# A change to a kernel

A Trainium2 kernel in Tile for eight cores. Each change is traced through the code before it is run; then its result is given, and at the end why.

## The inputs

From the reference program:

~~~python
kernel_name = 'mk_decoder_postln_d1_seqx_r4_27f9b8'
~~~

The reference program's inputs, by name, type and shape, before any split over the cores:

~~~text
x: bfloat16 [2, 1024, 256]
ctx_1024: bfloat16 [2, 77, 256]
L0_attn_Wq: bfloat16 [256, 1024]
L0_attn_Wk: bfloat16 [256, 1024]
L0_attn_Wv: bfloat16 [256, 1024]
L0_attn_Wo: bfloat16 [1024, 256]
L0_attn_bo: bfloat16 [256]
L0_xattn_w_q: bfloat16 [256, 1024]
L0_xattn_w_k: bfloat16 [256, 1024]
L0_xattn_w_v: bfloat16 [256, 1024]
L0_xattn_w_o: bfloat16 [1024, 256]
L0_ffn_w_r: bfloat16 [256, 1]
L0_ffn_b_r: bfloat16 [1]
L0_ffn_W1: bfloat16 [256, 1024]
L0_ffn_b1: bfloat16 [1024]
L0_ffn_W2: bfloat16 [1024, 256]
L0_ffn_b2: bfloat16 [256]
~~~

## The kernel

This version passes the check below.

~~~python
import numpy as np
from concourse import mybir
import concourse.bass as bass
from concourse.masks import make_identity
AF = mybir.ActivationFunctionType
ALU = mybir.AluOpType
BF = mybir.dt.bfloat16
F32 = mybir.dt.float32
F16 = mybir.dt.float16
GROUPS = [list(range(8))]
AX = ("core_a", "core_b", "hbm")
EPS = 1e-5
def input_shard_spec():
    return {
        "L0_attn_Wq": (None, AX),
        "L0_attn_Wk": (None, AX),
        "L0_attn_Wv": (None, AX),
        "L0_xattn_w_k": (None, AX),
        "L0_xattn_w_v": (None, AX),
    }
def _rope_tables():
    d = np.arange(128) % 64
    freq = 1.0 / 10000.0 ** ((d // 2) * 2 / 64.0)
    ang = freq[:, None] * np.arange(1024)[None, :]
    cos = np.cos(ang)
    sin = np.sin(ang) * np.where(d % 2 == 0, -1.0, 1.0)[:, None]
    t = np.stack([cos.reshape(128, 2, 512), sin.reshape(128, 2, 512)], axis=2)
    return np.ascontiguousarray(t.astype(np.float16))
def _interleave(main, filler, per_step):
    done = False
    for k, _ in enumerate(main):
        for _ in range(per_step(k)):
            if not done:
                done = next(filler, "end") == "end"
    for _ in filler:
        pass
def kernel(tc, ins, outs):
    nc = tc.nc
    out = outs[0]
    x, ctx = ins["x"], ins["ctx_1024"]
    rope_d = nc.inline_tensor(_rope_tables(), name="rope_tables")
    pid = nc.sync.partition_id()
    with (
        tc.sbuf_pool(name="const", bufs=1) as cp,
        tc.sbuf_pool(name="work", bufs=2) as wp,
        tc.sbuf_pool(name="pp", bufs=4) as pp,
        tc.psum_pool(name="psS", bufs=2) as psS,
        tc.psum_pool(name="psO", bufs=2) as psO,
        tc.psum_pool(name="psM", bufs=2) as psM,
    ):
        def ld(shape, src, name, dt=BF, eng=None):
            t = cp.tile(shape, dt, name=name)
            (eng or nc.sync).dma_start(out=t[:], in_=src)
            return t
        def mm(o, l, r, start=True, stop=True, **k):
            nc.tensor.matmul(o, lhsT=l, rhs=r, start=start, stop=stop, **k)
        def mtile(shape, dt=F32):
            return psM.tile(shape, dt, name="m", tag="m")
        def otile(shape, dt=F32):
            return psO.tile(shape, dt, name="o", tag="o")
        def stile(shape, dt=F32):
            return psS.tile(shape, dt, name="s", tag="s")
        ones = cp.tile([128, 128], BF, name="ones")
        nc.gpsimd.memset(ones[:], 1.0)
        idb = cp.tile([128, 128], BF, name="idb")
        nc.gpsimd.affine_select(out=idb[:], in_=ones[:], pattern=[[1, 128]], compare_op=ALU.is_equal,
                                fill=0.0, base=0, channel_multiplier=-1)
        warm = cp.tile([128, 512], BF, name="warm")
        nc.vector.memset(warm[:], 0.0)
        wps = stile([128, 512])
        for _ in range(7):
            mm(wps[:], warm[:, 0:128], warm[:])
        xt = cp.tile([128, 8, 256], BF, name="xt")
        def ldx(h):
            nc.sync.dma_start(
                out=xt[:, 4 * h:4 * h + 4, :],
                in_=x[0, 512 * h:512 * h + 512, :].rearrange("(n p) c -> p n c", p=128))
        def cols(name):
            return ins[name].rearrange("(c p) n -> p c n", p=128)
        ldx(0)
        wk = ld([128, 2, 128], cols("L0_attn_Wk"), "wk", eng=nc.scalar)
        wq = ld([128, 2, 128], cols("L0_attn_Wq"), "wq", eng=nc.scalar)
        rope0 = ld([128, 2, 512], rope_d[:, 0], "rope0", F16)
        ldx(1)
        wv = ld([128, 2, 128], cols("L0_attn_Wv"), "wv")
        xo = cp.tile([128, 2, 256], BF, name="xo")
        nc.sync.dma_start(out=xo[:], in_=x[:, bass.ds(pid * 128, 128), :].rearrange("b p c -> p b c"))
        rope1 = ld([128, 2, 512], rope_d[:, 1], "rope1", F16)
        rope = [rope0, rope1]
        ctx_t = ld([77, 2, 256], ctx.rearrange("b s c -> s b c"), "ctx_t")
        wk2 = ld([128, 2, 128], cols("L0_xattn_w_k"), "wk2")
        wv2 = ld([128, 2, 128], cols("L0_xattn_w_v"), "wv2")
        wo = ld([128, 8, 256], cols("L0_attn_Wo"), "wo")
        bor = ld([1, 256], ins["L0_attn_bo"][:].unsqueeze(0), "bor")
        wq2 = ld([128, 2, 1024], cols("L0_xattn_w_q"), "wq2")
        wo2 = ld([128, 8, 256], cols("L0_xattn_w_o"), "wo2")
        wr_bc = ld([128, 256], ins["L0_ffn_w_r"].rearrange("d o -> (d o)").partition_broadcast(128), "wr_bc")
        br_bc = ld([128, 1], ins["L0_ffn_b_r"][:].partition_broadcast(128), "br_bc")
        b1r = ld([1, 1024], ins["L0_ffn_b1"][:].unsqueeze(0), "b1r")
        b2r = ld([1, 256], ins["L0_ffn_b2"][:].unsqueeze(0), "b2r")
        w1 = ld([128, 2, 1024], cols("L0_ffn_W1"), "w1")
        w2 = ld([128, 8, 256], cols("L0_ffn_W2"), "w2")
        mhalf = cp.tile([128, 1], F32, name="mhalf")
        nc.vector.memset(mhalf[:], -0.5)
        def pair_swapped(w, name):
            t = cp.tile([128, 2, 128], BF, name=name)
            a = w[:].rearrange("p c (i two) -> p c i two", two=2)
            d = t[:].rearrange("p c (i two) -> p c i two", two=2)
            nc.vector.tensor_copy(d[:, :, :, 0], a[:, :, :, 1])
            nc.vector.tensor_copy(d[:, :, :, 1], a[:, :, :, 0])
            return t
        wks = pair_swapped(wk, "wks")
        wqs = pair_swapped(wq, "wqs")
        idf = cp.tile([128, 128], F32, name="idf")
        vaug = []
        for b in range(2):
            t = cp.tile([128, 8, 2, 65], BF, name=f"vaug{b}")
            nc.gpsimd.memset(t[:, :, :, 64:65], 1.0)
            vaug.append(t)
        xT = [cp.tile([128, 8, 2, 128], BF, name=f"xT{b}") for b in range(2)]
        QT = [cp.tile([128, 1024], F16, name=f"QT{b}") for b in range(2)]
        KT = [cp.tile([128, 1024], F16, name=f"KT{b}") for b in range(2)]
        OT = [cp.tile([128, 8, 128], BF, name=f"OT{b}") for b in range(2)]
        AT = [cp.tile([128, 8, 128], BF, name=f"AT{b}") for b in range(2)]
        rl = cp.tile([128, 2, 32], F32, name="rl")
        def exchange(dst, src, **pat):
            sem = free_sems.pop(0)
            inc = cc.remote_dma_broadcast_einops(dst[:], src[:], remote_sem=sem, **pat)
            cc.wait_inc(sem, inc, acquire=[dst[:]])
        def xT_local(h):
            for q, copy in enumerate((nc.scalar.copy, nc.vector.tensor_copy)):
                pt = mtile([128, 2, 2, 128], BF)
                for n in range(2):
                    for c in range(2):
                        nc.tensor.transpose(pt[:, n, c, :], xt[:, 4 * h + 2 * q + n, 128 * c:128 * c + 128], idb[:])
                copy(xT[0][:, 4 * h + 2 * q:4 * h + 2 * q + 2], pt[:])
        def xT_shared():
            pt = mtile([128, 2, 128], BF)
            for c in range(2):
                nc.tensor.transpose(pt[:, c, :], xo[:, 1, 128 * c:128 * c + 128], idb[:])
            xs = cp.tile([128, 2, 128], BF, name="xs")
            nc.vector.tensor_copy(xs[:], pt[:])
            exchange(xT[1], xs, repeat="R p c t -> S p R c t")
        def project(b, h):
            hs = slice(512 * h, 512 * h + 512)
            ns = slice(4 * h, 4 * h + 4)
            first = b == 0 and h == 0
            for w, ws, dst in ((wk, wks, KT[b]), (wq, wqs, QT[b])):
                p1 = mtile([128, 512])
                for c in range(2):
                    mm(p1[:], w[:, c, :], xT[b][:, ns, c, :], c == 0, c == 1)
                p2 = mtile([128, 512])
                for c in range(2):
                    mm(p2[:], ws[:, c, :], xT[b][:, ns, c, :], c == 0, c == 1)
                t1 = wp.tile([128, 512], F16, name="t1")
                t2 = wp.tile([128, 512], F16, name="t2")
                if first:
                    qs = wp.tile([128, 512], F16, name="qs")
                    nc.scalar.copy(qs[:], p1[:])
                nc.vector.tensor_tensor(out=t2[:], in0=p2[:], in1=rope[h][:, 1, :], op=ALU.mult)
                nc.vector.tensor_tensor(out=t1[:], in0=qs[:] if first else p1[:], in1=rope[h][:, 0, :], op=ALU.mult)
                (nc.vector if b == 0 else nc.gpsimd).tensor_tensor(out=dst[:, hs], in0=t1[:], in1=t2[:], op=ALU.add)
                yield
            pv = mtile([128, 512])
            for n in range(4):
                for c in range(2):
                    mm(pv[:, 128 * n:128 * n + 128], xT[b][:, 4 * h + n, c, :], wv[:, c, :], c == 0, c == 1)
            (nc.scalar.copy if b == 0 else nc.vector.tensor_copy)(
                vaug[b][:, ns, :, 0:64], pv[:].rearrange("p (n h d) -> p n h d", n=4, h=2))
            yield
        def attention(b):
            seq = [(i, k) for i in range(8) for k in range(i + 1)]
            state = {}
            def scores(g):
                s_ps = stile([128, 2, 4, 128])
                p_sb = pp.tile([128, 2, 4, 128], BF, name="p")
                for j, (i, k) in enumerate(seq[g:g + 4]):
                    for h in range(2):
                        r = slice(64 * h, 64 * h + 64)
                        mm(s_ps[:, h, j, :], KT[b][r, 128 * k:128 * k + 128], QT[b][r, 128 * i:128 * i + 128])
                nc.scalar.activation(p_sb[:], s_ps[:], AF.Exp, scale=0.125)
                for j, (i, k) in enumerate(seq[g:g + 4]):
                    if i == k:
                        nc.gpsimd.affine_select(
                            out=p_sb[:, :, j, :], in_=p_sb[:, :, j, :], pattern=[[0, 2], [1, 128]],
                            compare_op=ALU.is_ge, fill=0.0, base=0, channel_multiplier=-1)
                state[g] = p_sb
            def values(g):
                p_sb = state.pop(g)
                for j, (i, k) in enumerate(seq[g:g + 4]):
                    q = i % 2
                    if k == 0 and q == 0:
                        state["o"] = otile([128, 2, 2, 65])
                    o_ps = state["o"]
                    for h in range(2):
                        mm(o_ps[:, q, h, :], p_sb[:, h, j, :], vaug[b][:, k, h, :],
                           k == 0 and q == 0 and h == 0, k == i, skip_group_check=True)
                    if k == i and q == 1:
                        r = rl[:, b, 2 * i - 2:2 * i + 2].rearrange("p (q h) -> p q h", q=2)
                        nc.vector.reciprocal(r, o_ps[:, :, :, 64])
                        on = wp.tile([128, 2, 2, 64], BF, name="on")
                        nc.vector.tensor_tensor(out=on[:], in0=o_ps[:, :, :, 0:64],
                                                in1=r.unsqueeze(3).to_broadcast([128, 2, 2, 64]), op=ALU.mult)
                        ot = otile([128, 2, 128], BF)
                        for qq in range(2):
                            nc.tensor.transpose(ot[:, qq, :], on[:, qq].rearrange("p h d -> p (h d)"), idb[:])
                        nc.vector.tensor_copy(OT[b][:, i - 1:i + 1, :], ot[:])
            scores(0)
            yield
            for g in range(4, 36, 4):
                scores(g)
                values(g - 4)
                yield
            values(32)
            exchange(AT[b], OT[b], rearrange="R p S f -> S p R f")
            yield
        kT2 = cp.tile([128, 8, 2, 77], BF, name="kT2")
        v2aug = cp.tile([77, 8, 2, 2, 65], BF, name="v2aug")
        def ctx_kv():
            cT = cp.tile([128, 2, 2, 77], BF, name="cT")
            pt = mtile([128, 2, 2, 128], BF)
            for c in range(2):
                for b in range(2):
                    nc.tensor.transpose(pt[:, c, b, 0:77], ctx_t[:, b, 128 * c:128 * c + 128], idb[0:77, 0:77])
            nc.vector.tensor_copy(cT[:], pt[:, :, :, 0:77])
            yield
            p = mtile([128, 2, 77])
            for c in range(2):
                mm(p[:], wk2[:, c, :], cT[:, c], c == 0, c == 1)
            kme = cp.tile([128, 2, 77], BF, name="kme")
            nc.vector.tensor_copy(kme[:], p[:])
            exchange(kT2, kme, repeat="R p b s -> S p R b s")
            yield
            p = mtile([128, 2, 128])
            for b in range(2):
                for c in range(2):
                    mm(p[0:77, b, :], cT[:, c, b, :], wv2[:, c, :], c == 0, c == 1)
            vme = cp.tile([77, 2, 2, 65], BF, name="vme")
            nc.gpsimd.memset(vme[:, :, :, 64:65], 1.0)
            nc.vector.tensor_copy(vme[:, :, :, 0:64], p[0:77].rearrange("p b (h d) -> p b h d", h=2))
            exchange(v2aug, vme, repeat="R p b h d -> S p R b h d")
            yield
        def lt(shape, dt, name, b):
            return wp.tile(shape, dt, name=f"{name}_{b}")
        def ln_stats(r, b):
            st = lt([128, 6], F32, "st", b)
            mv = lt([128, 2], F32, "mv", b)
            ve = lt([128, 1], F32, "ve", b)
            rs = lt([128, 1], F32, "rs", b)
            nc.vector.bn_stats(st[:], r[:])
            nc.vector.bn_aggr(mv[:], st[:])
            nc.vector.tensor_scalar(out=ve[:], in0=mv[:, 1:2], scalar1=EPS, scalar2=None, op0=ALU.add)
            nc.gpsimd.tensor_tensor(out=rs[:], in0=ve[:], in1=mhalf[:], op=ALU.pow)
            return mv[:, 0:1], rs[:]
        def normalize(o, r, mean, rstd):
            nc.vector.tensor_scalar(out=o[:], in0=r[:], scalar1=mean, scalar2=rstd, op0=ALU.subtract, op1=ALU.mult)
        wall = [cp.tile([128, 8, 2], F32, name=f"wall{b}") for b in range(2)]
        og = [cp.tile([128, 8, 256], BF, name=f"og{b}") for b in range(2)]
        def post(b):
            alloc = mtile if b == 0 else stile
            hot = b == 1
            def heat(n, src):
                if hot:
                    w = otile([128, 512])
                    for _ in range(n):
                        mm(w[:], warm[:, 0:128], src)
            def transpose2(src, name):
                pt = alloc([128, 2, 128], BF)
                for c in range(2):
                    nc.tensor.transpose(pt[:, c, :], src[:, 128 * c:128 * c + 128], idb[:])
                d = lt([128, 2, 128], BF, name, b)
                nc.vector.tensor_copy(d[:], pt[:])
                return d
            p = alloc([128, 256])
            mm(p[:], idb[:], xo[:, b, :], True, False)
            mm(p[:], ones[0:1, :], bor[:], False, False)
            for r in range(8):
                mm(p[:], AT[b][:, r, :], wo[:, r, :], False, r == 7)
            heat(5, AT[b][:, 0:4, :])
            yield
            mean, rstd = ln_stats(p, b)
            x1b = lt([128, 256], BF, "x1b", b)
            normalize(x1b, p, mean, rstd)
            x1 = lt([128, 256], F32, "x1", b)
            normalize(x1, p, mean, rstd)
            x1lo = lt([128, 256], BF, "x1lo", b)
            nc.vector.tensor_tensor(out=x1lo[:], in0=x1[:], in1=x1b[:], op=ALU.subtract)
            x1T = transpose2(x1b, "x1T")
            yield
            q2 = lt([128, 8, 128], BF, "q2", b)
            for f in range(2):
                pq = alloc([128, 4, 128])
                for m in range(4):
                    for c in range(2):
                        mm(pq[:, m, :], wq2[:, c, 128 * (4 * f + m):128 * (4 * f + m) + 128], x1T[:, c, :], c == 0, c == 1)
                (nc.vector.tensor_copy if f == 0 else nc.scalar.copy)(q2[:, 4 * f:4 * f + 4, :], pq[:])
                yield
            on = lt([128, 16, 64], BF, "on2", b)
            for f in range(2):
                s = [alloc([128, 4, 128]) for _ in range(2)]
                for m in range(4):
                    for h in range(2):
                        r = slice(64 * h, 64 * h + 64)
                        mm(s[h][0:77, m, :], kT2[r, 4 * f + m, b, :], q2[r, 4 * f + m, :])
                p2 = []
                for h in range(2):
                    p2.append(lt([128, 4, 128], BF, "p2", b))
                    nc.scalar.activation(p2[h][0:77], s[h][0:77], AF.Exp, scale=0.125)
                yield
                for h in range(2):
                    o = alloc([128, 4, 65])
                    for m in range(4):
                        mm(o[:, m, :], p2[h][0:77, m, :], v2aug[:, 4 * f + m, b, h, :])
                    r = rl[:, b, 16 + 8 * f + 4 * h:20 + 8 * f + 4 * h]
                    nc.vector.reciprocal(r, o[:, :, 64])
                    ov = on[:, 8 * f:8 * f + 8, :].rearrange("p (m h) d -> p m h d", h=2)
                    nc.vector.tensor_tensor(out=ov[:, :, h, :], in0=o[:, :, 0:64],
                                            in1=r.unsqueeze(2).to_broadcast([128, 4, 64]), op=ALU.mult)
                yield
            o2T = lt([128, 8, 128], BF, "o2T", b)
            onf = on[:].rearrange("p h d -> p (h d)")
            for f in range(2):
                pt = alloc([128, 4, 128], BF)
                for m in range(4):
                    nc.tensor.transpose(pt[:, m, :], onf[:, 128 * (4 * f + m):128 * (4 * f + m) + 128], idb[:])
                (nc.vector.tensor_copy if f == 0 else nc.scalar.copy)(o2T[:, 4 * f:4 * f + 4, :], pt[:])
            yield
            p = alloc([128, 256])
            mm(p[:], idb[:], x1b[:], True, False)
            mm(p[:], idb[:], x1lo[:], False, False)
            for r in range(8):
                mm(p[:], o2T[:, r, :], wo2[:, r, :], False, r == 7)
            heat(5, o2T[:, 0:4, :])
            yield
            mean, rstd = ln_stats(p, b)
            x2b = lt([128, 256], BF, "x2b", b)
            normalize(x2b, p, mean, rstd)
            x2 = lt([128, 256], F32, "x2", b)
            normalize(x2, p, mean, rstd)
            x2T = transpose2(x2b, "x2T")
            br_f = lt([128, 1], F32, "br_f", b)
            nc.vector.tensor_copy(br_f[:], br_bc[:])
            wf = lt([128, 2], F32, "wf", b)
            junk = lt([128, 256], F32, "junk", b)
            nc.vector.memset(wf[:, 1:2], 0.0)
            nc.vector.tensor_tensor_reduce(out=junk[:], in0=x2[:], in1=wr_bc[:], scale=1.0, scalar=br_f[:],
                                           op0=ALU.mult, op1=ALU.add, accum_out=wf[:, 0:1])
            exchange(wall[b], wf, repeat="R p f -> S p R f")
            yield
            hT = lt([128, 8, 128], BF, "hT", b)
            for f in range(2):
                ph = alloc([128, 4, 128])
                for m in range(4):
                    cs = slice(128 * (4 * f + m), 128 * (4 * f + m) + 128)
                    for c in range(2):
                        mm(ph[:, m, :], w1[:, c, cs], x2T[:, c, :], c == 0, False)
                    mm(ph[:, m, :], b1r[:, cs], ones[0:1, :], False, True)
                nc.scalar.activation(hT[:, 4 * f:4 * f + 4, :], ph[:], AF.Gelu)
                yield
            wb = lt([128, 128], F32, "wb", b)
            nc.vector.tensor_copy(wb[:], wf[:, 0:1].to_broadcast([128, 128]))
            if b == 0:
                make_identity(nc, idf[:])
            prow = alloc([128, 128])
            nc.tensor.transpose(prow[:], wb[:], idf[:])
            cmp = lt([128, 8, 128], BF, "cmp", b)
            nc.vector.tensor_tensor(out=cmp[:], in0=wall[b][:, :, 0:1].to_broadcast([128, 8, 128]),
                                    in1=prow[:].unsqueeze(1).to_broadcast([128, 8, 128]), op=ALU.is_ge)
            pc = alloc([128, 1])
            for r in range(8):
                mm(pc[:], cmp[:, r, :], ones[:, 0:1], r == 0, r == 7)
            sel = lt([128, 2], F32, "sel", b)
            nc.vector.tensor_scalar(out=sel[:, 0:1], in0=pc[:], scalar1=511.5, scalar2=None, op0=ALU.is_le)
            nc.vector.tensor_scalar(out=sel[:, 1:2], in0=sel[:, 0:1], scalar1=-1.0, scalar2=2.0, op0=ALU.mult, op1=ALU.add)
            tmp = lt([128, 256], F32, "tmp", b)
            nc.vector.tensor_scalar(out=tmp[:], in0=x2[:], scalar1=sel[:, 1:2], scalar2=None, op0=ALU.mult)
            yield
            p = alloc([128, 256])
            mm(p[:], ones[0:1, :], b2r[:], True, False)
            for r in range(8):
                mm(p[:], hT[:, r, :], w2[:, r, :], False, r == 7)
            r3 = lt([128, 256], F32, "r3", b)
            nc.vector.scalar_tensor_tensor(out=r3[:], in0=p[:], scalar=sel[:, 0:1], in1=tmp[:], op0=ALU.mult, op1=ALU.add)
            ob = lt([128, 256], BF, "ob", b)
            mean, rstd = ln_stats(r3, b)
            normalize(ob, r3, mean, rstd)
            exchange(og[b], ob, repeat="R p f -> S p R f")
            nc.sync.dma_start(out=out[b].rearrange("(r p) c -> p r c", p=128), in_=og[b][:])
            yield
        def chain(*gens):
            for g in gens:
                yield from g
        with tc.collective(
            replica_groups=GROUPS, sems=9,
            shared_outs=[t[:] for t in (xT[1], kT2, v2aug, *AT, *wall, *og)],
        ) as cc:
            free_sems = list(cc.sems)
            xT_local(0)
            for _ in project(0, 0):
                pass
            xT_shared()
            xT_local(1)
            fill = chain(project(0, 1), ctx_kv(), project(1, 0), project(1, 1))
            _interleave(attention(0), fill, lambda k: (3, 2, 2, 2, 2, 2, 2, 2, 2, 2)[k])
            for _ in attention(1):
                pass
            for b in range(2):
                for _ in post(b):
                    pass
~~~

## The check

Each version is built for the chip and then run in the instruction-level simulator with its race detector on. The run must end, and the outputs must be finite and agree with the reference within bounds. A version can fail by a data race, a semaphore race, a deadlock, NaN or inf, wrong values, a read of memory that it has not written, or a refusal by the build. The simulator fills memory that was never written with NaN and refuses most reads of bytes that still belong to an earlier tile. Tile gives a tile its slot at its first write; tiles of one tag take their slots in the order in which the code first writes them, while other ready work may be reordered; a deadlock over slots is found when the kernel is built.

## Change 1, to the kernel above

~~~diff
--- before.py
+++ after.py
@@ -1,9 +1,11 @@
+import heapq
 import numpy as np
 from concourse import mybir
 import concourse.bass as bass
 from concourse.masks import make_identity
 AF = mybir.ActivationFunctionType
 ALU = mybir.AluOpType
+ET = mybir.EngineType
 BF = mybir.dt.bfloat16
 F32 = mybir.dt.float32
 F16 = mybir.dt.float16
@@ -26,14 +28,24 @@
     sin = np.sin(ang) * np.where(d % 2 == 0, -1.0, 1.0)[:, None]
     t = np.stack([cos.reshape(128, 2, 512), sin.reshape(128, 2, 512)], axis=2)
     return np.ascontiguousarray(t.astype(np.float16))
-def _interleave(main, filler, per_step):
-    done = False
-    for k, _ in enumerate(main):
-        for _ in range(per_step(k)):
-            if not done:
-                done = next(filler, "end") == "end"
-    for _ in filler:
-        pass
+def _emit_in_time_order(*starts):
+    heap, n = [], 0
+    for t, g in starts:
+        heapq.heappush(heap, (t, n, g))
+        n += 1
+    while heap:
+        t, _, g = heapq.heappop(heap)
+        try:
+            step = next(g)
+            while not isinstance(step, (int, float)):
+                delay, other = step
+                heapq.heappush(heap, (t + delay, n, other))
+                n += 1
+                step = next(g)
+        except StopIteration:
+            continue
+        heapq.heappush(heap, (t + step, n, g))
+        n += 1
 def kernel(tc, ins, outs):
     nc = tc.nc
     out = outs[0]
@@ -60,16 +72,26 @@
             return psO.tile(shape, dt, name="o", tag="o")
         def stile(shape, dt=F32):
             return psS.tile(shape, dt, name="s", tag="s")
+        def lt(shape, dt, name, b):
+            return wp.tile(shape, dt, name=f"{name}_{b}")
+        warm = cp.tile([128, 512], BF, name="warm")
+        nc.vector.memset(warm[:], 0.0)
         ones = cp.tile([128, 128], BF, name="ones")
         nc.gpsimd.memset(ones[:], 1.0)
         idb = cp.tile([128, 128], BF, name="idb")
         nc.gpsimd.affine_select(out=idb[:], in_=ones[:], pattern=[[1, 128]], compare_op=ALU.is_equal,
                                 fill=0.0, base=0, channel_multiplier=-1)
-        warm = cp.tile([128, 512], BF, name="warm")
-        nc.vector.memset(warm[:], 0.0)
-        wps = stile([128, 512])
-        for _ in range(7):
-            mm(wps[:], warm[:, 0:128], warm[:])
+        mhalf = cp.tile([128, 1], F32, name="mhalf")
+        nc.vector.memset(mhalf[:], -0.5)
+        idf = cp.tile([128, 128], F32, name="idf")
+        make_identity(nc, idf[:])
+        vaug = []
+        for b in range(2):
+            t = cp.tile([128, 8, 2, 65], BF, name=f"vaug{b}")
+            nc.gpsimd.memset(t[:, :, :, 64:65], 1.0)
+            vaug.append(t)
+        vme = cp.tile([77, 2, 2, 65], BF, name="vme")
+        nc.gpsimd.memset(vme[:, :, :, 64:65], 1.0)
         xt = cp.tile([128, 8, 256], BF, name="xt")
         def ldx(h):
             nc.sync.dma_start(
@@ -80,11 +102,11 @@
         ldx(0)
         wk = ld([128, 2, 128], cols("L0_attn_Wk"), "wk", eng=nc.scalar)
         wq = ld([128, 2, 128], cols("L0_attn_Wq"), "wq", eng=nc.scalar)
+        xo = cp.tile([128, 2, 256], BF, name="xo")
+        nc.sync.dma_start(out=xo[:], in_=x[:, bass.ds(pid * 128, 128), :].rearrange("b p c -> p b c"))
         rope0 = ld([128, 2, 512], rope_d[:, 0], "rope0", F16)
         ldx(1)
         wv = ld([128, 2, 128], cols("L0_attn_Wv"), "wv")
-        xo = cp.tile([128, 2, 256], BF, name="xo")
-        nc.sync.dma_start(out=xo[:], in_=x[:, bass.ds(pid * 128, 128), :].rearrange("b p c -> p b c"))
         rope1 = ld([128, 2, 512], rope_d[:, 1], "rope1", F16)
         rope = [rope0, rope1]
         ctx_t = ld([77, 2, 256], ctx.rearrange("b s c -> s b c"), "ctx_t")
@@ -100,77 +122,86 @@
         b2r = ld([1, 256], ins["L0_ffn_b2"][:].unsqueeze(0), "b2r")
         w1 = ld([128, 2, 1024], cols("L0_ffn_W1"), "w1")
         w2 = ld([128, 8, 256], cols("L0_ffn_W2"), "w2")
-        mhalf = cp.tile([128, 1], F32, name="mhalf")
-        nc.vector.memset(mhalf[:], -0.5)
-        def pair_swapped(w, name):
-            t = cp.tile([128, 2, 128], BF, name=name)
-            a = w[:].rearrange("p c (i two) -> p c i two", two=2)
-            d = t[:].rearrange("p c (i two) -> p c i two", two=2)
-            nc.vector.tensor_copy(d[:, :, :, 0], a[:, :, :, 1])
-            nc.vector.tensor_copy(d[:, :, :, 1], a[:, :, :, 0])
-            return t
-        wks = pair_swapped(wk, "wks")
-        wqs = pair_swapped(wq, "wqs")
-        idf = cp.tile([128, 128], F32, name="idf")
-        vaug = []
-        for b in range(2):
-            t = cp.tile([128, 8, 2, 65], BF, name=f"vaug{b}")
-            nc.gpsimd.memset(t[:, :, :, 64:65], 1.0)
-            vaug.append(t)
         xT = [cp.tile([128, 8, 2, 128], BF, name=f"xT{b}") for b in range(2)]
         QT = [cp.tile([128, 1024], F16, name=f"QT{b}") for b in range(2)]
         KT = [cp.tile([128, 1024], F16, name=f"KT{b}") for b in range(2)]
         OT = [cp.tile([128, 8, 128], BF, name=f"OT{b}") for b in range(2)]
         AT = [cp.tile([128, 8, 128], BF, name=f"AT{b}") for b in range(2)]
         rl = cp.tile([128, 2, 32], F32, name="rl")
-        def exchange(dst, src, **pat):
-            sem = free_sems.pop(0)
-            inc = cc.remote_dma_broadcast_einops(dst[:], src[:], remote_sem=sem, **pat)
-            cc.wait_inc(sem, inc, acquire=[dst[:]])
+        kT2 = cp.tile([128, 8, 2, 77], BF, name="kT2")
+        v2aug = cp.tile([77, 8, 2, 2, 65], BF, name="v2aug")
+        wall = [cp.tile([128, 8, 2], F32, name=f"wall{b}") for b in range(2)]
+        og = [cp.tile([128, 8, 256], BF, name=f"og{b}") for b in range(2)]
+        wks = cp.tile([128, 2, 128], BF, name="wks")
+        wqs = cp.tile([128, 2, 128], BF, name="wqs")
+        def swap_pairs(w, t):
+            a = w[:].rearrange("p c (i two) -> p c i two", two=2)
+            d = t[:].rearrange("p c (i two) -> p c i two", two=2)
+            nc.vector.tensor_copy(d[:, :, :, 0], a[:, :, :, 1])
+            nc.vector.tensor_copy(d[:, :, :, 1], a[:, :, :, 0])
+        def dummy(n, src=None):
+            w = otile([128, 512])
+            for _ in range(n):
+                mm(w[:], warm[:, 0:128], warm[:] if src is None else src)
         def xT_local(h):
-            for q, copy in enumerate((nc.scalar.copy, nc.vector.tensor_copy)):
+            for q, copy in enumerate((nc.vector.tensor_copy, nc.scalar.copy)):
                 pt = mtile([128, 2, 2, 128], BF)
                 for n in range(2):
                     for c in range(2):
                         nc.tensor.transpose(pt[:, n, c, :], xt[:, 4 * h + 2 * q + n, 128 * c:128 * c + 128], idb[:])
                 copy(xT[0][:, 4 * h + 2 * q:4 * h + 2 * q + 2], pt[:])
         def xT_shared():
-            pt = mtile([128, 2, 128], BF)
+            pt = otile([128, 2, 128], BF)
             for c in range(2):
                 nc.tensor.transpose(pt[:, c, :], xo[:, 1, 128 * c:128 * c + 128], idb[:])
             xs = cp.tile([128, 2, 128], BF, name="xs")
-            nc.vector.tensor_copy(xs[:], pt[:])
+            nc.scalar.copy(xs[:], pt[:])
             exchange(xT[1], xs, repeat="R p c t -> S p R c t")
-        def project(b, h):
+        traced = set()
+        def until(*names):
+            while not traced.issuperset(names):
+                yield 0.1
+        def project(b, h, which):
             hs = slice(512 * h, 512 * h + 512)
             ns = slice(4 * h, 4 * h + 4)
-            first = b == 0 and h == 0
-            for w, ws, dst in ((wk, wks, KT[b]), (wq, wqs, QT[b])):
-                p1 = mtile([128, 512])
+            if which == "v":
+                pv = mtile([128, 512])
+                for n in range(4):
+                    for c in range(2):
+                        mm(pv[:, 128 * n:128 * n + 128], xT[b][:, 4 * h + n, c, :], wv[:, c, :], c == 0, c == 1)
+                yield 0.7
+                (nc.scalar.copy if b == 0 else nc.vector.tensor_copy)(
+                    vaug[b][:, ns, :, 0:64], pv[:].rearrange("p (n h d) -> p n h d", n=4, h=2))
+                traced.add((b, h, which))
+                yield 0.5
+                return
+            w, ws, dst = (wk, wks, KT[b]) if which == "k" else (wq, wqs, QT[b])
+            p = []
+            for ww in (w, ws):
+                p.append(mtile([128, 512]))
                 for c in range(2):
-                    mm(p1[:], w[:, c, :], xT[b][:, ns, c, :], c == 0, c == 1)
-                p2 = mtile([128, 512])
-                for c in range(2):
-                    mm(p2[:], ws[:, c, :], xT[b][:, ns, c, :], c == 0, c == 1)
-                t1 = wp.tile([128, 512], F16, name="t1")
-                t2 = wp.tile([128, 512], F16, name="t2")
-                if first:
-                    qs = wp.tile([128, 512], F16, name="qs")
-                    nc.scalar.copy(qs[:], p1[:])
-                nc.vector.tensor_tensor(out=t2[:], in0=p2[:], in1=rope[h][:, 1, :], op=ALU.mult)
-                nc.vector.tensor_tensor(out=t1[:], in0=qs[:] if first else p1[:], in1=rope[h][:, 0, :], op=ALU.mult)
-                (nc.vector if b == 0 else nc.gpsimd).tensor_tensor(out=dst[:, hs], in0=t1[:], in1=t2[:], op=ALU.add)
-                yield
-            pv = mtile([128, 512])
-            for n in range(4):
-                for c in range(2):
-                    mm(pv[:, 128 * n:128 * n + 128], xT[b][:, 4 * h + n, c, :], wv[:, c, :], c == 0, c == 1)
-            (nc.scalar.copy if b == 0 else nc.vector.tensor_copy)(
-                vaug[b][:, ns, :, 0:64], pv[:].rearrange("p (n h d) -> p n h d", n=4, h=2))
-            yield
+                    mm(p[-1][:], ww[:, c, :], xT[b][:, ns, c, :], c == 0, c == 1)
+            yield 0.7
+            t1 = wp.tile([128, 512], F16, name="t1")
+            t2 = wp.tile([128, 512], F16, name="t2")
+            a = p[0]
+            if b == 0:
+                a = wp.tile([128, 512], F16, name="qs")
+                nc.scalar.copy(a[:], p[0][:])
+            yield 0.4
+            if b == 0:
+                nc.vector.tensor_tensor(out=t2[:], in0=p[1][:], in1=rope[h][:, 1, :], op=ALU.mult)
+                nc.vector.tensor_tensor(out=t1[:], in0=a[:], in1=rope[h][:, 0, :], op=ALU.mult)
+            else:
+                nc.vector.tensor_tensor(out=t1[:], in0=a[:], in1=rope[h][:, 0, :], op=ALU.mult)
+                nc.vector.tensor_tensor(out=t2[:], in0=p[1][:], in1=rope[h][:, 1, :], op=ALU.mult)
+            nc.vector.tensor_tensor(out=dst[:, hs], in0=t1[:], in1=t2[:], op=ALU.add)
+            traced.add((b, h, which))
+            yield 0.8
         def attention(b):
             seq = [(i, k) for i in range(8) for k in range(i + 1)]
             state = {}
+            pending = []
             def scores(g):
                 s_ps = stile([128, 2, 4, 128])
                 p_sb = pp.tile([128, 2, 4, 128], BF, name="p")
@@ -201,21 +232,37 @@
                         on = wp.tile([128, 2, 2, 64], BF, name="on")
                         nc.vector.tensor_tensor(out=on[:], in0=o_ps[:, :, :, 0:64],
                                                 in1=r.unsqueeze(3).to_broadcast([128, 2, 2, 64]), op=ALU.mult)
-                        ot = otile([128, 2, 128], BF)
-                        for qq in range(2):
-                            nc.tensor.transpose(ot[:, qq, :], on[:, qq].rearrange("p h d -> p (h d)"), idb[:])
-                        nc.vector.tensor_copy(OT[b][:, i - 1:i + 1, :], ot[:])
+                        pending.append((i, on))
+            def finish():
+                while pending:
+                    i, on = pending.pop()
+                    ot = otile([128, 2, 128], BF)
+                    for qq in range(2):
+                        nc.tensor.transpose(ot[:, qq, :], on[:, qq].rearrange("p h d -> p (h d)"), idb[:])
+                    nc.vector.tensor_copy(OT[b][:, i - 1:i + 1, :], ot[:])
+            yield from until((b, 0, "k"), (b, 0, "q"))
             scores(0)
-            yield
-            for g in range(4, 36, 4):
+            yield 0.9
+            scores(4)
+            yield 0.9
+            for g in range(8, 36, 4):
+                if g == 8:
+                    yield from until((b, 0, "v"), (b, 1, "k"), (b, 1, "q"))
+                if g == 16:
+                    yield from until((b, 1, "v"))
                 scores(g)
-                values(g - 4)
-                yield
+                finish()
+                values(g - 8)
+                yield 0.95
+            finish()
+            values(28)
+            yield 0.95
+            finish()
             values(32)
+            yield 0.7
+            finish()
             exchange(AT[b], OT[b], rearrange="R p S f -> S p R f")
-            yield
-        kT2 = cp.tile([128, 8, 2, 77], BF, name="kT2")
-        v2aug = cp.tile([77, 8, 2, 2, 65], BF, name="v2aug")
+            yield 2.0, post(b)
         def ctx_kv():
             cT = cp.tile([128, 2, 2, 77], BF, name="cT")
             pt = mtile([128, 2, 2, 128], BF)
@@ -223,25 +270,20 @@
                 for b in range(2):
                     nc.tensor.transpose(pt[:, c, b, 0:77], ctx_t[:, b, 128 * c:128 * c + 128], idb[0:77, 0:77])
             nc.vector.tensor_copy(cT[:], pt[:, :, :, 0:77])
-            yield
+            yield 0.7
             p = mtile([128, 2, 77])
             for c in range(2):
                 mm(p[:], wk2[:, c, :], cT[:, c], c == 0, c == 1)
             kme = cp.tile([128, 2, 77], BF, name="kme")
             nc.vector.tensor_copy(kme[:], p[:])
-            exchange(kT2, kme, repeat="R p b s -> S p R b s")
-            yield
             p = mtile([128, 2, 128])
             for b in range(2):
                 for c in range(2):
                     mm(p[0:77, b, :], cT[:, c, b, :], wv2[:, c, :], c == 0, c == 1)
-            vme = cp.tile([77, 2, 2, 65], BF, name="vme")
-            nc.gpsimd.memset(vme[:, :, :, 64:65], 1.0)
             nc.vector.tensor_copy(vme[:, :, :, 0:64], p[0:77].rearrange("p b (h d) -> p b h d", h=2))
+            yield 0.8
+            exchange(kT2, kme, repeat="R p b s -> S p R b s")
             exchange(v2aug, vme, repeat="R p b h d -> S p R b h d")
-            yield
-        def lt(shape, dt, name, b):
-            return wp.tile(shape, dt, name=f"{name}_{b}")
         def ln_stats(r, b):
             st = lt([128, 6], F32, "st", b)
             mv = lt([128, 2], F32, "mv", b)
@@ -254,16 +296,11 @@
             return mv[:, 0:1], rs[:]
         def normalize(o, r, mean, rstd):
             nc.vector.tensor_scalar(out=o[:], in0=r[:], scalar1=mean, scalar2=rstd, op0=ALU.subtract, op1=ALU.mult)
-        wall = [cp.tile([128, 8, 2], F32, name=f"wall{b}") for b in range(2)]
-        og = [cp.tile([128, 8, 256], BF, name=f"og{b}") for b in range(2)]
         def post(b):
             alloc = mtile if b == 0 else stile
-            hot = b == 1
             def heat(n, src):
-                if hot:
-                    w = otile([128, 512])
-                    for _ in range(n):
-                        mm(w[:], warm[:, 0:128], src)
+                if b == 1:
+                    dummy(n, src)
             def transpose2(src, name):
                 pt = alloc([128, 2, 128], BF)
                 for c in range(2):
@@ -277,16 +314,16 @@
             for r in range(8):
                 mm(p[:], AT[b][:, r, :], wo[:, r, :], False, r == 7)
             heat(5, AT[b][:, 0:4, :])
-            yield
+            yield 1.5
             mean, rstd = ln_stats(p, b)
+            yield 1.5
             x1b = lt([128, 256], BF, "x1b", b)
             normalize(x1b, p, mean, rstd)
+            yield 0.5
+            x1T = transpose2(x1b, "x1T")
             x1 = lt([128, 256], F32, "x1", b)
             normalize(x1, p, mean, rstd)
-            x1lo = lt([128, 256], BF, "x1lo", b)
-            nc.vector.tensor_tensor(out=x1lo[:], in0=x1[:], in1=x1b[:], op=ALU.subtract)
-            x1T = transpose2(x1b, "x1T")
-            yield
+            yield 0.5
             q2 = lt([128, 8, 128], BF, "q2", b)
             for f in range(2):
                 pq = alloc([128, 4, 128])
@@ -294,9 +331,13 @@
                     for c in range(2):
                         mm(pq[:, m, :], wq2[:, c, 128 * (4 * f + m):128 * (4 * f + m) + 128], x1T[:, c, :], c == 0, c == 1)
                 (nc.vector.tensor_copy if f == 0 else nc.scalar.copy)(q2[:, 4 * f:4 * f + 4, :], pq[:])
-                yield
+                yield 0.6
+            x1lo = lt([128, 256], BF, "x1lo", b)
+            nc.vector.tensor_tensor(out=x1lo[:], in0=x1[:], in1=x1b[:], op=ALU.subtract)
             on = lt([128, 16, 64], BF, "on2", b)
-            for f in range(2):
+            onf = on[:].rearrange("p h d -> p (h d)")
+            o2T = lt([128, 8, 128], BF, "o2T", b)
+            def xscores(f):
                 s = [alloc([128, 4, 128]) for _ in range(2)]
                 for m in range(4):
                     for h in range(2):
@@ -304,9 +345,10 @@
                         mm(s[h][0:77, m, :], kT2[r, 4 * f + m, b, :], q2[r, 4 * f + m, :])
                 p2 = []
                 for h in range(2):
-                    p2.append(lt([128, 4, 128], BF, "p2", b))
+                    p2.append(lt([128, 4, 128], BF, f"p2{h}", b))
                     nc.scalar.activation(p2[h][0:77], s[h][0:77], AF.Exp, scale=0.125)
-                yield
+                return p2
+            def xvalues(f, p2):
                 for h in range(2):
                     o = alloc([128, 4, 65])
                     for m in range(4):
@@ -316,28 +358,40 @@
                     ov = on[:, 8 * f:8 * f + 8, :].rearrange("p (m h) d -> p m h d", h=2)
                     nc.vector.tensor_tensor(out=ov[:, :, h, :], in0=o[:, :, 0:64],
                                             in1=r.unsqueeze(2).to_broadcast([128, 4, 64]), op=ALU.mult)
-                yield
-            o2T = lt([128, 8, 128], BF, "o2T", b)
-            onf = on[:].rearrange("p h d -> p (h d)")
-            for f in range(2):
+            def otrans(f):
                 pt = alloc([128, 4, 128], BF)
                 for m in range(4):
                     nc.tensor.transpose(pt[:, m, :], onf[:, 128 * (4 * f + m):128 * (4 * f + m) + 128], idb[:])
-                (nc.vector.tensor_copy if f == 0 else nc.scalar.copy)(o2T[:, 4 * f:4 * f + 4, :], pt[:])
-            yield
+                nc.scalar.copy(o2T[:, 4 * f:4 * f + 4, :], pt[:])
+            pa = xscores(0)
+            yield 1.0
+            pb = xscores(1)
+            yield 0.8
+            xvalues(0, pa)
+            yield 1.0
+            xvalues(1, pb)
+            yield 0.7
+            otrans(0)
+            yield 0.6
+            otrans(1)
+            yield 0.8
             p = alloc([128, 256])
             mm(p[:], idb[:], x1b[:], True, False)
             mm(p[:], idb[:], x1lo[:], False, False)
             for r in range(8):
                 mm(p[:], o2T[:, r, :], wo2[:, r, :], False, r == 7)
             heat(5, o2T[:, 0:4, :])
-            yield
+            act_next = lt([128, 2], F32, "act_next", b)
+            nc.scalar.activation(act_next[:, 0:1], mhalf[:], AF.Gelu)
+            yield 1.5
             mean, rstd = ln_stats(p, b)
+            yield 1.5
             x2b = lt([128, 256], BF, "x2b", b)
             normalize(x2b, p, mean, rstd)
+            yield 0.5
+            x2T = transpose2(x2b, "x2T")
             x2 = lt([128, 256], F32, "x2", b)
             normalize(x2, p, mean, rstd)
-            x2T = transpose2(x2b, "x2T")
             br_f = lt([128, 1], F32, "br_f", b)
             nc.vector.tensor_copy(br_f[:], br_bc[:])
             wf = lt([128, 2], F32, "wf", b)
@@ -345,27 +399,35 @@
             nc.vector.memset(wf[:, 1:2], 0.0)
             nc.vector.tensor_tensor_reduce(out=junk[:], in0=x2[:], in1=wr_bc[:], scale=1.0, scalar=br_f[:],
                                            op0=ALU.mult, op1=ALU.add, accum_out=wf[:, 0:1])
-            exchange(wall[b], wf, repeat="R p f -> S p R f")
-            yield
+            yield 0.5
             hT = lt([128, 8, 128], BF, "hT", b)
             for f in range(2):
                 ph = alloc([128, 4, 128])
                 for m in range(4):
                     cs = slice(128 * (4 * f + m), 128 * (4 * f + m) + 128)
+                    mm(ph[:, m, :], b1r[:, cs], ones[0:1, :], True, False)
                     for c in range(2):
-                        mm(ph[:, m, :], w1[:, c, cs], x2T[:, c, :], c == 0, False)
-                    mm(ph[:, m, :], b1r[:, cs], ones[0:1, :], False, True)
+                        mm(ph[:, m, :], w1[:, c, cs], x2T[:, c, :], False, c == 1)
                 nc.scalar.activation(hT[:, 4 * f:4 * f + 4, :], ph[:], AF.Gelu)
-                yield
+                if f == 0:
+                    yield 0.5
+                    exchange(wall[b], wf, repeat="R p f -> S p R f")
+                    yield 0.5
+            nc.scalar.activation(act_next[:, 1:2], mhalf[:], AF.Exp)
             wb = lt([128, 128], F32, "wb", b)
             nc.vector.tensor_copy(wb[:], wf[:, 0:1].to_broadcast([128, 128]))
-            if b == 0:
-                make_identity(nc, idf[:])
+            yield 0.4
             prow = alloc([128, 128])
             nc.tensor.transpose(prow[:], wb[:], idf[:])
+            yield 0.5
             cmp = lt([128, 8, 128], BF, "cmp", b)
             nc.vector.tensor_tensor(out=cmp[:], in0=wall[b][:, :, 0:1].to_broadcast([128, 8, 128]),
                                     in1=prow[:].unsqueeze(1).to_broadcast([128, 8, 128]), op=ALU.is_ge)
+            p = alloc([128, 256])
+            mm(p[:], ones[0:1, :], b2r[:], True, False)
+            for r in range(8):
+                mm(p[:], hT[:, r, :], w2[:, r, :], False, r == 7)
+            yield 1.2
             pc = alloc([128, 1])
             for r in range(8):
                 mm(pc[:], cmp[:, r, :], ones[:, 0:1], r == 0, r == 7)
@@ -374,36 +436,58 @@
             nc.vector.tensor_scalar(out=sel[:, 1:2], in0=sel[:, 0:1], scalar1=-1.0, scalar2=2.0, op0=ALU.mult, op1=ALU.add)
             tmp = lt([128, 256], F32, "tmp", b)
             nc.vector.tensor_scalar(out=tmp[:], in0=x2[:], scalar1=sel[:, 1:2], scalar2=None, op0=ALU.mult)
-            yield
-            p = alloc([128, 256])
-            mm(p[:], ones[0:1, :], b2r[:], True, False)
-            for r in range(8):
-                mm(p[:], hT[:, r, :], w2[:, r, :], False, r == 7)
             r3 = lt([128, 256], F32, "r3", b)
             nc.vector.scalar_tensor_tensor(out=r3[:], in0=p[:], scalar=sel[:, 0:1], in1=tmp[:], op0=ALU.mult, op1=ALU.add)
+            mean, rstd = ln_stats(r3, b)
+            yield 2.5
             ob = lt([128, 256], BF, "ob", b)
-            mean, rstd = ln_stats(r3, b)
             normalize(ob, r3, mean, rstd)
             exchange(og[b], ob, repeat="R p f -> S p R f")
             nc.sync.dma_start(out=out[b].rearrange("(r p) c -> p r c", p=128), in_=og[b][:])
-            yield
-        def chain(*gens):
-            for g in gens:
-                yield from g
+        def head():
+            dummy(6)
+            xT_local(0)
+            swap_pairs(wk, wks)
+            xT_shared()
+            yield 0.6
+            yield 0.0, project(0, 0, "k")
+            yield 0.9
+            swap_pairs(wq, wqs)
+            yield 0.0, project(0, 0, "q")
+            yield 1.2
+            xT_local(1)
+            yield 0.3
+            yield 0.0, project(0, 0, "v")
+            yield 0.9
+            yield 0.0, project(0, 1, "k")
+            yield 0.0, attention(0)
+            yield 1.2
+            yield 0.0, project(0, 1, "q")
+            yield 1.2
+            yield 0.0, project(0, 1, "v")
+            yield 1.5
+            yield 0.0, project(1, 0, "k")
+            yield 1.5
+            yield 0.0, project(1, 0, "q")
+            yield 1.5
+            yield 0.0, project(1, 0, "v")
+            yield 1.2
+            yield 0.0, ctx_kv()
+            yield 1.0
+            yield 0.0, attention(1)
+            yield 0.0, project(1, 1, "k")
+            yield 1.5
+            yield 0.0, project(1, 1, "q")
+            yield 1.5
+            yield 0.0, project(1, 1, "v")
         with tc.collective(
             replica_groups=GROUPS, sems=9,
             shared_outs=[t[:] for t in (xT[1], kT2, v2aug, *AT, *wall, *og)],
         ) as cc:
             free_sems = list(cc.sems)
-            xT_local(0)
-            for _ in project(0, 0):
-                pass
-            xT_shared()
-            xT_local(1)
-            fill = chain(project(0, 1), ctx_kv(), project(1, 0), project(1, 1))
-            _interleave(attention(0), fill, lambda k: (3, 2, 2, 2, 2, 2, 2, 2, 2, 2)[k])
-            for _ in attention(1):
-                pass
-            for b in range(2):
-                for _ in post(b):
-                    pass
+            def exchange(dst, src, **pat):
+                sem = free_sems.pop(0)
+                inc = cc.remote_dma_broadcast_einops(dst[:], src[:], remote_sem=sem, **pat)
+                cc.wait_inc(sem, inc, acquire=[dst[:]])
+            with tc.manual_schedule(engines={ET.PE, ET.Activation, ET.DVE, ET.Pool}):
+                _emit_in_time_order((0.0, head()))
~~~

### Trace

1. Hunks in order.
 - Imports: `heapq`, `ET`. `_interleave` becomes `_emit_in_time_order`, a heap of (time, serial, generator).
 - Set-up: `lt` moves up. `warm`, `mhalf`, `idf`, `vaug` ones and `vme` ones are written early. `wps` goes. The `xo` load moves ahead of `rope0`.
 - `wks`/`wqs` become empty tiles filled by `swap_pairs`. `dummy` writes tag "o". `xT_shared` moves from tag "m" to "o", with its copy on ScalarE.
 - `project` is split by k/q/v, with yields between its matmuls and its PSUM reads.
 - `attention` runs values two groups behind scores; the transposes of `on` go through `pending`/`finish`; it spawns `post(b)`.
 - `ctx_kv` sends both exchanges at its end.
 - `post`: reordered steps, tags "p20"/"p21", `act_next`, bias first in FFN1, FFN2 matmuls before `pc`.
 - `head` drives all under `tc.manual_schedule` for PE, Activation, DVE and Pool.

2. Does the heap driver run? `yield 0.0, project(...)` gives a tuple, so `delay, other = step` pushes the child, and `step = next(g)` continues. Serial `n` is unique, so generators are never compared. After `yield 2.0, post(b)` the next call raises StopIteration inside the `try`, and `continue` drops that generator. `exchange`, `cc`, `free_sems` and `post` are closures bound before the driver starts. No name is missing.

3. Emission times for the head.
 - 0.0: `dummy`, `xT_local(0)`, `swap_pairs(wk, wks)`, `xT_shared`.
 - k00 (project(0,0,"k")) emits matmuls at 0.6, `qs` at 1.3, the multiplies at 1.7.
 - q00 at 1.5, 2.2, 2.6, after `swap_pairs(wq, wqs)` at 1.5.
 - `xT_local(1)` at 2.7. v00 at 3.0 and 3.7.
 - k01 at 3.9, 4.6, 5.0. q01 at 5.1, 5.8, 6.2. v01 at 6.3 and 7.0.
 - k10 7.8–8.9, q10 9.3–10.4, v10 10.8–11.5.
 - `ctx_kv` 12.0, 12.7, 13.5. k11 13.0–14.1, q11 14.5–15.6, v11 16.0–16.7.
 Every `wks`/`wqs`/`xT` half is written before a reader is emitted.

4. Can the two "m" slots close a cycle now that engine order is fixed? The only overlap of two projections is q00's matmuls at 1.5 against k00's DVE read at 1.7. PE waits there for `qs` (ScalarE, 1.3) and for `in0=p[1][:]` (DVE, 1.7). DVE has only `swap_pairs(wq, wqs)` in front of that read, which depends on a DMA. So DVE gets through and PE proceeds. `xT_local(1)` at 2.7 needs both slots and copies on DVE; had it preceded q00's read at 2.6, DVE would wait on PE and PE on DVE. It comes 0.1 later, so the cycle does not form. k11 at 13.0 follows `ctx_kv`'s copies of 12.7. post(0) at 16.6 takes one slot while `pv` of v11 holds the other until 16.7; its first DVE read comes at 18.1.

5. Attention(0). scores(0) at 3.9 and scores(4) at 4.8 cover (0,0) to (3,1), columns below 512: halves k00 and q00. At 5.7 `until` spins to about 6.2, when q01 is traced. scores(8) has (4,0), which needs q01. values(0) reads `vaug` blocks 0 and 1, written by v00. The first k=4 is index 14, in values(12) at g=20, and the wait at g=16 demands v01. No read precedes its writer in trace order. Later g are 0.95 apart, g=32 near 12.0, tail 12.95, 13.9, 14.6.

6. Is `until` ever endless? attention(1) starts at 13.0 and wants k11, q11 before g=8 and v11 before g=16. `head` does not wait on attention, so these reach `traced` at 14.1, 15.6 and 16.7.

7. Tag "o", two slots. values(0) finishes pair 0 at index 2, then index 3 (2,0) opens the second `o`. At g=12 `finish` writes `ot` into the first slot, whose readers (`reciprocal`, `tensor_tensor`) are already emitted on DVE. Index 10 (4,0) in values(8) opens the third `o` after the `ot` copy is emitted. Last trip: index 35 (7,7) completes in values(32); the final `finish` precedes `exchange(AT[b], ...)`, so all eight blocks of `OT` are written. attention(1)'s first `o` comes near 15.6, after attention(0) ended. `on` has at most one pending.

8. Tag "s" and "p". Each scores emits its Exp at once. Live `p` is three (g, g-4, g-8) of four; at 13.9 attention(0) keeps one while attention(1) holds two. Both fit.

9. post on two slots. First `p` lives until the second `normalize`; `transpose2` takes the other slot. In `xscores` both `s` are read at once by ScalarE. "p20" and "p21" hold pa and pb in two buffers each, so `xscores(1)` before `xvalues(0)` fits. At the end: `prow`, then `p`, then `pc` as third. `cmp`, the only reader of `prow`, is emitted before `p`'s matmuls and waits only for `wall` and `prow`; `pc` needs `cmp` anyway. `p` stays until `r3`. For b=1 the tag is "s", free after attention(1) ends near 23.9; post(1) starts at 25.9. The two posts therefore share no PSUM tag.

10. Does the bias-first group in FFN1 lose a sum? Each m does start on the bias, then two without start. By the Trainium skill, first_mm clears the bits of the whole bank, not the data; each group is complete before the next m starts, so the cleared bits harm nothing.

11. Semaphores and exchanges: xT[1], kT2, v2aug, two AT, two wall, two og make nine, equal to `sems=9`. The emission is the same on every core. Each send is traced before its own `wait_inc`, and no send needs a later arrival. Which engine carries those waits is not printed; even on the in-order Pool queue, `affine_select` and `pow` would only be delayed. `vme`'s ones column is written at set-up and the rest at 12.7, before the send at 13.5. `wf` is whole before its send.

12. New operands. `xs` by ScalarE from PSUM is legal. `act_next` reads `mhalf` (written at set-up) and is never read. For b=1 the projection add moves from Pool to DVE, SBUF only. `t1` reads one PSUM operand at most. `idf` is built once before any `transpose`. Added SBUF is about 4 KiB for the p2 tags plus small tiles; the rough total is near 185 KiB against 208.

13. Weighing. No read ahead of its writer, no slot cycle and no numeric change came up. The riskiest place is slot deadlock under fixed order: `xT_local(1)` against q00, closed by `yield 1.2` in `head`, which puts it after q00's reads. What remains is the unseen behaviour of `manual_schedule` with the collective. The forecast is a pass.

Verdict before the run: it passes the check (chance of passing: 80 in 100).

### Result

The version passed the check.

## Why change 1 passed

A near version read memory that it had not written, or went out of bounds:

~~~text
concourse.bass_interp.WorkerFailure: Worker process crashed during simulation: 1 (exit code 1), 2 (exit code 1), 3 (exit code 1), 4 (exit code 1), 5 (exit code 1), 6 (exit code 1), 7 (exit code 1), 8 (exit code 1)
Worker 1 raised RuntimeError: Attempt to read data for sbuf tensor QT0_176 (id: 36) accessed memory that's uninitialized
(The other workers' errors are in this exception's `raised`, and on stderr.)
~~~

From that version to this one:

~~~diff
--- before.py
+++ after.py
@@ -158,4 +158,8 @@
             nc.scalar.copy(xs[:], pt[:])
             exchange(xT[1], xs, repeat="R p c t -> S p R c t")
+        traced = set()
+        def until(*names):
+            while not traced.issuperset(names):
+                yield 0.1
         def project(b, h, which):
             hs = slice(512 * h, 512 * h + 512)
@@ -169,4 +173,5 @@
                 (nc.scalar.copy if b == 0 else nc.vector.tensor_copy)(
                     vaug[b][:, ns, :, 0:64], pv[:].rearrange("p (n h d) -> p n h d", n=4, h=2))
+                traced.add((b, h, which))
                 yield 0.5
                 return
@@ -192,4 +197,5 @@
                 nc.vector.tensor_tensor(out=t2[:], in0=p[1][:], in1=rope[h][:, 1, :], op=ALU.mult)
             nc.vector.tensor_tensor(out=dst[:, hs], in0=t1[:], in1=t2[:], op=ALU.add)
+            traced.add((b, h, which))
             yield 0.8
         def attention(b):
@@ -235,4 +241,5 @@
                         nc.tensor.transpose(ot[:, qq, :], on[:, qq].rearrange("p h d -> p (h d)"), idb[:])
                     nc.vector.tensor_copy(OT[b][:, i - 1:i + 1, :], ot[:])
+            yield from until((b, 0, "k"), (b, 0, "q"))
             scores(0)
             yield 0.9
@@ -240,4 +247,8 @@
             yield 0.9
             for g in range(8, 36, 4):
+                if g == 8:
+                    yield from until((b, 0, "v"), (b, 1, "k"), (b, 1, "q"))
+                if g == 16:
+                    yield from until((b, 1, "v"))
                 scores(g)
                 finish()
@@ -434,7 +445,4 @@
             exchange(og[b], ob, repeat="R p f -> S p R f")
             nc.sync.dma_start(out=out[b].rearrange("(r p) c -> p r c", p=128), in_=og[b][:])
-        def run_all(*gens):
-            for g in gens:
-                yield from g
         def head():
             dummy(6)
~~~

Traces now run in the order of guessed times, and a read traced ahead of its writer gets no dependency on it. The first weak point is `attention(0)` against `project(0, 1, "q")`. `head` starts attention at 3.9, so `scores(0)` is traced at 3.9 and `scores(4)` at 4.8, and the loop reaches g=8 at 5.7. `seq[8:12]` is (3,2), (3,3), (4,0), (4,1), so `scores(8)` reads `QT[0]` from column 512 on. That half is written by the closing add of `project(0, 1, "q")`, which starts at 5.1 and is traced only at 6.2.

The line that holds is `yield from until((b, 0, "v"), (b, 1, "k"), (b, 1, "q"))`. It polls every 0.1 until `traced.add((b, h, which))` has run behind that add.

The near version lacks `traced` and `until`, with the same delays, and its message names `QT0_176` as uninitialized. That fits the 0.5 gap; the reading instruction is not printed, but by these times `scores(8)` is the only reader of `QT[0]` traced ahead of its writer. By the same arithmetic `attention(1)` would reach g=8 at 14.8 against `QT[1]` traced at 15.6 (not run).

`until` always ends: `head` waits on no attention and starts every awaited `project`. Missing `traced.add` for "v" would make it spin.

On a chip. No chip run of this version is shown, and a pass in the simulator leaves that open.

The trace in hindsight. The forecast was right. Step 5 decided it: it found that scores(8) "needs q01" and that `until` spins to about 6.2.

Step 4 is false in "had it preceded q00's read at 2.6, DVE would wait on PE and PE on DVE". Between 2.2 and 2.6 the first `pt` would need only the slot of `p[0]`, already freed by `qs` on ScalarE. Its copy on DVE then runs, and the `t2` multiply behind it frees `p[1]` (not run). A cycle needs the transposes ahead of `qs`, before 2.2, and runs through ScalarE. Step 13 therefore names the wrong riskiest place; the near run points to the `QT` read.

Step 11 left open who carries the waits: `wait_inc` by default executes nothing and holds no engine. The pass settles step 13's doubt about `manual_schedule` with the collective.

To carry over. Where generators are traced by estimated times, compare for each tile half the trace time of its first read with that of its last writer, and look for a guard tied to the writer's own trace instead of to a delay.
